# A change to a kernel

A Trainium2 kernel in raw Bass. Each change is traced through the code before it is run; then its result is given, and at the end why.

## The inputs

From the reference program:

~~~python
kernel_name = 'mk_gnn_ffn_d1_gnn_r8_116ae7'
~~~

The reference program's inputs, by name, type and shape:

~~~text
x: float32 [6250, 256]
src: int32 [100000]
dst: int32 [100000]
edge_attr_3: float32 [100000, 3]
L0_gnn_W: float32 [256, 256]
L0_gnn_a_src: float32 [8, 32]
L0_gnn_a_dst: float32 [8, 32]
L0_gnn_edge_W: float32 [256, 3]
L0_gnn_edge_b: float32 [256]
L0_gnn_bias: float32 [256]
L0_ffn_Wr: float32 [256, 8]
L0_ffn_br: float32 [8]
L0_ffn_ln_g: float32 [8, 256]
L0_ffn_ln_b: float32 [8, 256]
L0_ffn_W1: float32 [8, 256, 1024]
L0_ffn_b1: float32 [8, 1024]
L0_ffn_W2: float32 [8, 1024, 256]
L0_ffn_b2: float32 [8, 256]
~~~

## The kernel

This version passes the check below. Parts that the changes do not touch are left out, as marked.

~~~python
from contextlib import ExitStack
import concourse.bass as bass
from concourse import mybir
F32 = mybir.dt.float32
I32 = mybir.dt.int32
BF16 = mybir.dt.bfloat16
ALU = mybir.AluOpType
ACT = mybir.ActivationFunctionType
AX = mybir.AxisListType
ds = bass.ds
P = 128
PARTS = 3
N, IN, H, D, EF, E = 6250, 256, 8, 32, 3, 100000
X, HID, TOPK = 8, 1024, 2
HD = H * D
KH = IN // P
HW = H * (D + 1)
HS = HD + H
J = -(-N // P)
NP = J * P
GT = 7
GROUPS = J // GT
TILES = (2, 5, 7, 7, 7, 7, 7, 4, 3)
FIRST = [sum(TILES[:i]) for i in range(len(TILES) + 1)]
U = 2
UE = U * P
CS = 8
CT = CS * U
SLOTS = -(-(-(-E // UE) + J - 1) // CS) * CS
PAIRS = SLOTS - J + 1
T = PAIRS * U
NCH = SLOTS // CS
EP = T * P
R = 8
AF = PARTS * EF
AK = PARTS * AF + PARTS
assert AK <= 32
# ... lines 38 to 46 stand in the diff
assert MOE_TILES % 2
XS_TILES = MOE_TILES + 2
AHEAD = 3
LIST_TILES = MOE_TILES + AHEAD + 1
LN_EPS = 1e-5
BIG = 1.5e38
assert GROUPS * GT == J == FIRST[-1] and max(TILES) == GT and SLOTS % CS == 0 and RING % 2 == 0
H_AT = 0
# ... lines 55 to 58 left out
ACC_AT = W2_AT + W2_WORDS
ACC_WORDS = J * HS
B1_AT = ACC_AT
B1_WORDS = X * HID
REST_AT = ACC_AT + ACC_WORDS
ARENA = REST_AT + EA_WORDS + 2722
LOGITS_AT = ARENA - J * X
EX_AT = B1_AT + B1_WORDS
W2_LATE = 6
XB = 3
XB_AT = W2_AT
XB_END = W2_AT + W2_LATE * (HID // P) * IN
XT_AT = ACC_AT + 2 * KH * HID + 2 * HID
IOTA_WORDS = X + J + XS_TILES + LIST_TILES
IOTA_AT = LOGITS_AT - P - IOTA_WORDS
# ... lines 74 to 76 left out
def semaphores(nc, ctx, *names):
    return [ctx.enter_context(nc.semaphore(n)) for n in names]
def merge_stats(nc, dve, st, mv, turn, merged, var_made):
    nc.vector.tensor_tensor(mv[:, 0, :], st[:, :, 1], st[:, :, 4], ALU.add).then_inc(merged, 1)
    nc.vector.tensor_tensor(mv[:, 1, :], st[:, :, 1], st[:, :, 4], ALU.subtract).then_inc(merged, 1)
# ... lines 82 to 87 left out
def prepare(nc, c, d):
    with ExitStack() as ctx:
        (consts_made, zeros_made, w_loaded, small_loaded, hi_loaded, hi_made, val_in_psum, below_made, counted,
         j_made, t_made, t_moved, wa_made, wa_copied, stats, merged, var_made, sd_made, rs_made, xn_made,
         xT_made, xT_copied, h_made, h_copied, zeros_stored, tiles_gathered, rel_made, src_made, turned,
         turned_back, derived, links_made, cut, rests, split) = semaphores(
            nc, ctx, "p_consts", "p_zeros", "p_w", "p_small", "p_hi", "p_himade", "p_val", "p_below", "p_counted",
# ... lines 95 to 97 left out
        rows_stored, lists_stored, rel_stored, prev_loaded = c.rows_stored, c.lists_stored, c.rel_stored, c.prev_loaded
        x_loaded = semaphores(nc, ctx, "p_x0", "p_x1", "p_x2", "p_x3_on")
        class Region:
            def __init__(self, start, end):
                self.at, self.end = start, end
            def take(self, n, rows=slice(0, P)):
                self.at += n
                assert self.at <= self.end
                return c.arena[rows, self.at - n:self.at]
        work, lists = Region(H_AT + J * HS, ACC_AT), Region(ACC_AT, REST_AT)
# ... lines 108 to 112 left out
        rhs_h = work.take(KH * HS).rearrange("p (k n) -> p k n", k=KH)
        zeros = work.take(UE)
        below = work.take(PAIRS)
        slot_id, t_col, t_col_i, j_col, j_col_i = (work.take(SG) for _ in range(5))
# ... lines 117 to 121 left out
        hi_row, hi_tile, iota_t, val_row = (work.take(PAIRS, row) for _ in range(4))
        p_int, p_by32, p_by8 = (work.take(1) for _ in range(3))
        p_by32_f, p_by8_f, p_low = (work.take(1) for _ in range(3))
        bo_row, low_row = work.take(2 * 32), work.take(P)
        dst_rows, src_rows, rel, src_f, ea_rows = (lists.take(SG * n).rearrange("p (g e) -> p g e", g=SG) for n in (UE, UE, UE, UE, (EF + 1) * UE))
        link = lists.take(SG * UE)
        ends = lists.take(SG * 4).rearrange("p (g q) -> p g q", q=4)
        prev = lists.take(SG)
        PW = AF * UE // 2
        used = [x_all[:, b * EF * UE:(b + 1) * EF * UE] for b in range(2)]
        rest = [ap.rearrange("p (f k e) -> p f k e", f=EF, k=U) for ap in used]
        pieces = [(x_all[:, 2 * EF * UE:2 * EF * UE + PW] if g == SG - 1 else lists.take(PW)).bitcast(BF16).rearrange("p (j f k e) -> p j f k e", j=PARTS, f=EF, k=U)
                  for g in range(SG)]
        values = [ea_rows[:, g, :].rearrange("p (k f e) -> p f k e", k=U, f=EF + 1)[:, 0:EF] for g in range(SG)]
        FIRST = [16 + 6 * g for g in range(SG)]
        first_cut, second_cut = (1, 2, 4, 6), (3, 5, 7, 8)
        assert 2 * EF * UE + PW <= 2 * GT * IN
        h_parts = c.arena[:, REST_AT + EA_WORDS:REST_AT + EA_WORDS + GT * PARTS * HD // 2].bitcast(BF16).rearrange("p (k t n) -> p k t n", k=GT, t=PARTS)
        h_of = lambda i: h_all[:, i * GT * HS:(i + 1) * GT * HS].rearrange("p (k n) -> p k n", k=GT)[:, :, 0:HD]
        h_rest = lambda i: x_all[:, i * GT * IN:(i + 1) * GT * IN].rearrange("p (k n) -> p k n", k=GT)
        w_rows, w_rest, w_last = (work.take(HD) for _ in range(3))
        w_piece = work.take(HD // 2).bitcast(BF16)
        row32, past, part1, part2 = (work.take(1) for _ in range(4))
# ... lines 145 to 148 left out
        ps = c.psum
# ... lines 150 to 152 left out
        cuts = [(i, 0, GT) for i in range(GROUPS - 1)] + [(GROUPS - 1, 0, 4), (GROUPS - 1, 4, GT)]
        bank = lambda k: 2 if k == GT - 1 else k % 2
        block = ctx.enter_context(nc.Block())
        @block.gpsimd
        def _(pool):
# ... lines 158 to 163 left out
            pool.iota(slot_id, [[P, SG]], base=0, channel_multiplier=1, **ia).then_inc(consts_made, 1)
# ... lines 165 to 168 left out
            for g in range(SG):
# ... lines 170 to 173 left out
            for i in range(EARLY):
                pool.wait_ge(h_copied, (i + 1) * GT + 2)
                if i:
                    pool.wait_ge(c.parts_stored, 16 * i)
                pool.tensor_copy(h_parts[:, :, 0, :], h_of(i)).then_inc(split, 1)
                pool.wait_ge(split, 4 * i + 2)
                pool.tensor_copy(h_parts[:, :, 1, :], h_rest(i)).then_inc(split, 1)
        @block.sync
        def _(sp):
            with nc.allow_non_contiguous_dma(reason="last target of each edge pair"):
                sp.dma_start(hi_row.bitcast(I32), dst_pairs.rearrange("s e -> e s")[UE - 1:UE, :]).then_inc(hi_loaded, 16)
            for i in range(GROUPS):
# ... lines 186 to 193 left out
            with nc.allow_non_contiguous_dma(reason="column to row"):
# ... lines 195 to 197 left out
            def tables(n):
                i, k0, k1 = cuts[n]
                sp.wait_ge(h_copied, i * GT + k1 + 2)
                sp.dma_start(d.h_tab[(i * GT + k0) * P:(i * GT + k1) * P, :].rearrange("(k p) n -> p k n", p=P),
                             h_all[:, (i * GT + k0) * HS:(i * GT + k1) * HS].rearrange("p (k n) -> p k n", k=k1 - k0)).then_inc(rows_stored, 16)
# ... lines 203 to 206 left out
            def parts_of_rows(i):
                sp.wait_ge(split, 4 * i + 4)
                to = d.h_parts.rearrange("p (j n) t -> p j (n t)", j=J)[:, i * GT:(i + 1) * GT, 0:PARTS * HD]
                sp.dma_start(to, h_parts.rearrange("p k t n -> p k (t n)")).then_inc(c.parts_stored, 16)
            tables(0)
            tables(1)
            parts_of_rows(0)
            parts_of_rows(1)
            tables(2)
# ... lines 216 to 234 stand in the diff
                tables(n)
            sp.wait_ge(c.parts_stored, 16 * EARLY)
            sp.wait_ge(t_moved, 32)
            sp.wait_ge(small_loaded, 16 * 14)
        @block.scalar
        def _(act):
            act.sem_inc(h_copied, 2)
            act.dma_start(d.ew_flat.rearrange("f (h d) -> f h d", d=D), d.ew.rearrange("f (h d) -> f h d", d=D + 1)[:, :, 0:D]).then_inc(small_loaded, 16)
            act.dma_start(w_nat, d.W.rearrange("(k p) i -> p k i", p=P)).then_inc(w_loaded, 16)
            act.dma_start(a_bd, d.a_bd.rearrange("(k p) h -> p k h", p=P)).then_inc(w_loaded, 16)
            for k in range(KH):
                act.dma_start(rhs_h[:, k, 0:HD], d.WT[k * P:(k + 1) * P, :]).then_inc(w_loaded, 16)
            act.wait_ge(small_loaded, 16)
            act.wait_ge(zeros_made, 2)
            for r in range(4):
                act.dma_start(w_rows[32 * r:32 * r + PARTS * AF, :], d.ew_flat[0:EF, :].partition_broadcast(PARTS * PARTS)).then_inc(small_loaded, 16)
                act.dma_start(w_rows[32 * r + PARTS * AF:32 * r + AK, :], d.ew_flat[EF, :].partition_broadcast(PARTS)).then_inc(small_loaded, 16)
# ... lines 252 to 259 left out
            def take_xT(i, k):
                act.wait_ge(xT_made, i * GT + (k + 1))
                act.wait_ge(h_made, i * GT + (k + 1))
                nc.scalar.copy(xT[:, bank(k), :], ps[:, XT + bank(k), 0:IN]).then_inc(xT_copied, 1)
            def take_h(i, k):
                act.wait_ge(h_made, i * GT + (k + 3))
                nc.scalar.copy(h_all[:, ds((i * GT + k) * HS, HS)], ps[:, HB + bank(k), 0:HS]).then_inc(h_copied, 1)
            def turn_back(q):
                act.wait_ge(turned, q + 1)
                to = c.nrel[:, q * 4 * P:(q + 1) * 4 * P].rearrange("p (g s k) -> p g k s", s=P, k=U)
                of = ps[:, VAL + q, 0:4 * P].rearrange("p (g k s) -> p g k s", s=P, k=U)
                for g in range(2):
                    last = nc.scalar.activation(to[:, g], of[:, g], ACT.Copy, scale=-1.0)
                last.then_inc(turned_back, 1)
            def first_part(g):
                act.wait_ge(tiles_gathered, 16 * 3 * SG)
                act.wait_ge(xn_made, 2 * GT)
                nc.scalar.copy(pieces[g][:, 0], values[g]).then_inc(cut, 1)
            def second_part(g):
                act.wait_ge(rests, 2 * g + 1)
                nc.scalar.copy(pieces[g][:, 1], rest[g % 2]).then_inc(cut, 1)
            deviation(0)
            take_xT(0, 0)
            for i in range(GROUPS):
                for k in range(GT):
                    for g in range(SG):
# ... lines 286 to 291 left out
                    elif i + 1 < GROUPS:
                        take_xT(i + 1, 0)
                    take_h(i, k)
                    if k == 0 and i + 1 < GROUPS:
# ... lines 296 to 299 left out
        def _(pe):
# ... lines 301 to 319 left out
            def project(i, k):
                pe.wait_ge(xT_copied, i * GT + (k + 3))
                pe.wait_ge(h_copied, i * GT + (k + 1))
                for m in range(KH):
                    last = nc.tensor.matmul(ps[:, HB + bank(k), 0:HS], xT[:, bank(k), m * P:(m + 1) * P], rhs_h[:, m, :],
# ... lines 325 to 336 left out
            for i in range(GROUPS):
                for k in range(GT):
                    if k + 1 < GT:
                        turn(i, k + 1)
                    elif i + 1 < GROUPS:
# ... lines 342 to 348 left out
        def _(dve):
            def part_masks():
                nc.vector.scalar_tensor_tensor(row32, p_by32_f, -32.0, c.iota_p[:, :], ALU.mult, ALU.add).then_inc(derived, 1)
                dve.wait_ge(derived, 6)
                nc.vector.tensor_scalar(past, row32, float(PARTS * AF), None, ALU.is_ge).then_inc(derived, 1)
                dve.wait_ge(derived, 7)
                for n, mask in ((1, part1), (2, part2)):
                    nc.vector.scalar_tensor_tensor(mask, row32, float(n * AF), past, ALU.is_ge, ALU.subtract).then_inc(derived, 1)
                dve.wait_ge(derived, 9)
                for n, mask in ((1, part1), (2, part2)):
                    nc.vector.scalar_tensor_tensor(mask, row32, float(PARTS * AF + n), mask, ALU.is_ge, ALU.add).then_inc(derived, 1)
            def split_weights():
# ... lines 361 to 364 left out
                nc.vector.scalar_tensor_tensor(w_rest, w_piece, part1, w_rows, ALU.mult, ALU.subtract).then_inc(derived, 1)
# ... lines 366 to 368 left out
                nc.vector.scalar_tensor_tensor(w_last, w_piece, part2, w_rest, ALU.mult, ALU.subtract).then_inc(derived, 1)
# ... lines 370 to 395 left out
            def statistics(i, k):
                if k == 0:
                    dve.wait_ge(x_loaded[min(i, 3)], 16 if i < 3 else 16 * (GROUPS - 3))
# ... lines 399 to 406 left out
            def normalise(i, k):
                if i:
                    dve.wait_ge(xT_made, (i - 1) * GT + (k + 1))
                nc.vector.tensor_scalar(xn[:, k, :], x_all[:, (i * GT + k) * IN:(i * GT + k + 1) * IN], mv[:, 4, k:k + 1],
                                        rs[:, k:k + 1], ALU.subtract, ALU.mult).then_inc(xn_made, 1)
            tiles = rel.rearrange("p g (k e) -> p (g k) e", k=U)
            links = link.rearrange("p (t e) -> p t e", e=P)
            def targets_and_sources():
                dve.wait_ge(tiles_gathered, 16 * 3 * SG)
                dve.wait_ge(j_made, 2)
                nc.vector.tensor_tensor(rel, dst_rows.bitcast(I32), j_col.unsqueeze(2).to_broadcast([P, SG, UE]), ALU.subtract).then_inc(rel_made, 1)
                nc.vector.tensor_copy(src_f, src_rows.bitcast(I32)).then_inc(src_made, 1)
            def same_node():
# ... lines 420 to 422 left out
                for q in range(1, 4):
                    nc.vector.tensor_tensor(ends[:, :, q], rel[:, :, (0, 0, P - 1, P)[q]], rel[:, :, (0, P - 1, P, UE - 1)[q]], ALU.is_equal).then_inc(links_made, 1)
                dve.wait_ge(links_made, 2)
                nc.vector.tensor_scalar(links[:, :, 1:P], links[:, :, 1:P], -0.5, 2 * BIG, ALU.add, ALU.mult).then_inc(links_made, 1)
            def row_rest(i):
                dve.wait_ge(split, 4 * i + 1)
                nc.vector.tensor_tensor(h_rest(i), h_of(i), h_parts[:, :, 0, :], ALU.subtract).then_inc(split, 1)
            def last_of_rows(i):
                dve.wait_ge(split, 4 * i + 3)
                nc.vector.tensor_tensor(h_parts[:, :, 2, :], h_rest(i), h_parts[:, :, 1, :], ALU.subtract).then_inc(split, 1)
            def without_first(g):
# ... lines 434 to 436 left out
                nc.vector.tensor_tensor(rest[g % 2], values[g], pieces[g][:, 0], ALU.subtract).then_inc(rests, 1)
            def third_part(g):
                dve.wait_ge(cut, second_cut[g])
                dve.wait_ge(rests, 2 * g + 1)
                nc.vector.tensor_tensor(pieces[g][:, 2], rest[g % 2], pieces[g][:, 1], ALU.subtract).then_inc(rests, 1)
            def turn_back(q):
                dve.wait_ge(turned, 2 + q + 1)
                to = c.src[:, q * 4 * P:(q + 1) * 4 * P].rearrange("p (g s k) -> p g k s", s=P, k=U)
                of = ps[:, VAL + q, 0:4 * P].rearrange("p (g k s) -> p g k s", s=P, k=U)
                for g in range(2):
                    last = nc.vector.tensor_copy(to[:, g], of[:, g])
# ... lines 448 to 455 left out
            nc.vector.tensor_copy(rhs_h[:, :, HD:HS], ps[:, WA, 0:KH * H].rearrange("p (k h) -> p k h", k=KH)).then_inc(wa_copied, 1)
# ... lines 457 to 461 left out
            for g in range(SG):
# ... lines 463 to 468 left out
            dve.wait_ge(counted, SG)
            nc.vector.tensor_scalar(t_col, t_col, float(PAIRS - 1), None, ALU.min).then_inc(counted, 1)
            dve.wait_ge(counted, SG + 1)
            nc.vector.tensor_tensor(j_col, slot_id, t_col, ALU.subtract).then_inc(j_made, 1)
            nc.vector.tensor_copy(t_col_i.bitcast(I32), t_col).then_inc(t_made, 1)
            dve.wait_ge(j_made, 1)
            nc.vector.tensor_scalar(j_col_i.bitcast(I32), j_col, float(HS), None, ALU.mult).then_inc(t_made, 1)
            nc.vector.tensor_scalar(j_col, j_col, float(P), None, ALU.mult).then_inc(j_made, 1)
            for i in range(1, GROUPS):
                deviations(i)
                for k in range(GT):
                    for g in range(SG):
                        if i * GT + k == FIRST[g] + 15:
                            third_part(g)
# ... lines 483 to 491 stand in the diff
                if i + 1 < GROUPS:
                    merge(i + 1)
                if i == REL_AT:
                    targets_and_sources()
                if i == REL_AT + 1:
                    same_node()
            for q in range(2):
                turn_back(q)
            third_part(SG - 1)
# ... lines 501 to 503 left out
def load_words(nc, row, engine):
    _, values = nc.values_load_multi_w_load_instructions(
        row, engines=(engine,), min_val=0, max_val=(J - 1) * HS,
        skip_runtime_bounds_check_because="t(s) is capped at PAIRS - 1, and s - t(s) lies from 0 to J - 1 as targets lie below N")
    return values
def edges(nc, c, d):
    with ExitStack() as ctx:
        (hd_done, enc_done, red_done, agg_done, back_done, turned, chained, spread, factored, flipped) = semaphores(
            nc, ctx, "g_hd", "g_enc", "g_red", "g_agg", "g_back", "g_turned", "g_chained", "g_spread", "g_factored", "g_flipped")
        (split, relu_done, square_made, oh_made, red_taken, leaky_made, factor_made, exp_made, ex_made, first_kept) = semaphores(
            nc, ctx, "g_split", "g_relu", "g_square", "g_oh", "g_redtaken", "g_leaky", "g_factor", "g_exp", "g_ex", "g_first")
        (oht_made, prod_made, msg_made, acc_made, alpha_made, scanned, ends_made, chain_scanned, fall_made,
         joined, shifted, diag_made, scale_made, rescaled, cleared, ends_listed) = semaphores(
            nc, ctx, "g_oht", "g_prod", "g_msg", "g_acc", "g_alpha", "g_scanned", "g_ends", "g_cscanned", "g_fall",
            "g_joined", "g_shifted", "g_diag", "g_scale", "g_rescaled", "g_cleared", "g_endl")
        gathered = semaphores(nc, ctx, *[f"g_gat{k}" for k in range(GATS)])
# ... lines 520 to 526 stand in the diff
        def take(n, rows=slice(0, P)):
            nonlocal at
            at += n
# ... lines 530 to 538 stand in the diff
        rel = take(OT * 4 * UE).rearrange("p (b e) -> p b e", b=OT)
        ea = c.ea
        at = XB_AT + XB * GT * IN
        rows = take(RING * U * HS).rearrange("p (r k n) -> p r k n", r=RING, k=U)
        at, end = REST_AT + EA_WORDS, ARENA
        oh = take(OH * UE).rearrange("p (b k n) -> p b k n", b=OH, k=U)
        red = take(512)
        alpha, leaky, fwd, top, ex = (take(P) for _ in range(5))
# ... lines 547 to 555 left out
        ps = c.psum
        ENC, HDT, AGG = 0, 2, 4
        sm = lambda ch: 6 + ch % 2
        STEPS = SLOTS + LAG + 2
        def due(t, slots):
            ch = (t - slots) // CS - 1
            return [ch] if (t - slots) % CS == 0 and 0 <= ch < NCH else []
        ends = top[:, 0:P:P - 1]
        block = ctx.enter_context(nc.Block())
        def parts(ch):
            cut = min(CS, RING - ch * CS % RING)
            return [(0, cut)] + ([(cut, CS)] if cut < CS else [])
        def ring(ch, u0, u1):
            r0 = (ch * CS + u0) % RING
            return rows[:, r0:r0 + u1 - u0, :, :].rearrange("p r k n -> p (r k) n")
        @block.gpsimd
        def _(pool):
            pool.wait_ge(c.rows_stored, 16 * (GROUPS + 1))
            for s in range(SLOTS):
# ... lines 575 to 577 left out
                if s >= RING:
                    pool.wait_ge(agg_done, s - RING + 1)
                for k in range(U):
                    pool.indirect_dma_start(rows[:, s % RING, k, :], None, d.h_tab[:, :],
                                            bass.IndirectOffsetOnAxis(ap=c.src[:, s * U + k:s * U + k + 1], axis=0)).then_inc(gathered[half % GATS], 16)
        @block.sync
        def _(sp):
            def targets(half):
                if half >= OT:
                    sp.wait_ge(oht_made, half - OT + 1)
                sp.dma_start(rel[:, half % OT, :].rearrange("p (s e) -> p s e", e=UE), d.rel[1 + half * 4:1 + half * 4 + 4, :].partition_broadcast(P)
                             ).then_inc(rel_loaded[half % OT], 16)
# ... lines 590 to 603 stand in the diff
                for y in range(2):
                    pair = d.ea_slots[:, half * 4 + 2 * y:half * 4 + 2 * y + 2, :]
                    for x in range(2):
                        r = 32 * (2 * y + x)
                        sp.dma_start(ea[r:r + PARTS * AF, half % EB, :].rearrange("p (s e) -> p s e", e=UE), pair.partition_broadcast(PARTS)).then_inc(ea_loaded[half % EB], 16)
            def links(ch):
                if ch >= 2:
                    sp.wait_ge(shifted, ch - 1)
                sp.dma_start(link[:, ch % 2, 0:P], d.link[ch * CT:(ch + 1) * CT, :].unsqueeze(1).to_broadcast([CT, H, P])).then_inc(link_loaded[ch % 2], 16)
                sp.dma_start(chain_link[:, ch % 2, 0:2 * CT], d.ends[ch * 2 * CT:(ch + 1) * 2 * CT].partition_broadcast(H)).then_inc(link_loaded[ch % 2], 16)
            sp.wait_ge(c.lists_stored, 16 * SG)
            targets(0)
            attributes(0)
            nodes(0)
            targets(1)
            attributes(1)
            nodes(1)
            targets(2)
            attributes(2)
            sp.wait_ge(ends_listed, 2)
            sp.dma_start(d.ends.rearrange("(g p q) -> p g q", p=P, q=4), c.ends).then_inc(c.links_stored, 16)
            sp.wait_ge(c.links_stored, 32)
            links(0)
            links(1)
            for half in range(2, HALVES):
# ... lines 629 to 637 stand in the diff
            sp.wait_ge(alpha_made, 2 * NCH)
            for b in range(XB):
                sp.dma_start(c.x2[b][:, 0:TILES[b], :], d.x[FIRST[b] * P:FIRST[b + 1] * P, :].rearrange("(k p) i -> p k i", p=P)).then_inc(c.x_loaded[b], 16)
            w1 = c.arena[:, W1_AT:W1_AT + W1_WORDS].rearrange("p (k e n) -> p k e n", k=KH, e=X)
            for e in range(X):
                sp.dma_start(w1[:, :, e, :], d.W1[e].rearrange("(k p) n -> p k n", p=P)).then_inc(c.w1_loaded, 16)
        @block.scalar
# ... lines 645 to 655 stand in the diff
                    act.wait_ge(red_done, (g - RENC) // 4 + 1)
                nc.scalar.activation(renc[:, g % RENC, :, :], ps[:, ENC:ENC + 2, :], ACT.Relu).then_inc(relu_done, 1)
            def one_hot(a):
                if a >= OH:
                    act.wait_ge(agg_done, a - OH + 1)
                for k in range(U):
                    nc.scalar.activation(oh[:, a % OH, k, :], c.iota_row[:, :], ACT.Square, bias=c.nrel[:, a * U + k:a * U + k + 1]).then_inc(square_made, 1)
                act.wait_ge(square_made, U * (a + 1))
                nc.scalar.activation(oh[:, a % OH, :, :], oh[:, a % OH, :, :], ACT.Relu, bias=c.ones[:, 0:1], scale=-1.0).then_inc(oh_made, 1)
            def first_edge(ch):
                act.wait_ge(oht_made, 2 * ch + 1)
                nc.scalar.copy(first[:, ch % 4:ch % 4 + 1], oht[:, 2 * ch % OT, 0:1]).then_inc(first_kept, 1)
            def sums(ch):
                act.wait_ge(red_done, ch + 1)
                nc.scalar.copy(red, ps[:, sm(ch), :]).then_inc(red_taken, 1)
            def by_head(ch):
                act.wait_ge(turned, ch + 1)
                nc.scalar.copy(leaky, ps[:, sm(ch), 0:P]).then_inc(leaky_made, 1)
# ... lines 674 to 679 left out
            def weights(ch):
                act.wait_ge(flipped, ch + 1)
                for n, (u0, u1) in enumerate(parts(ch)):
                    last = nc.scalar.copy(ring(ch, u0, u1)[:, :, HD:HS], ps[:, sm(ch), P + u0 * U * H:P + u1 * U * H].rearrange("p (t h) -> p t h", h=H))
                last.then_inc(ex_made, 1)
            for t in range(STEPS):
                a = t - LAG
                for ch in due(t, 2):
                    sums(ch)
                for ch in due(t, 5):
                    by_head(ch)
                for ch in due(t, 9):
                    weights(ch)
                if t < SLOTS and t % 2 == 0:
# ... lines 694 to 703 stand in the diff
                    factor(ch)
                for ch in due(t, 8):
                    exponent(ch)
        @block.tensor
        def _(pe):
            def encode(g):
                half, y = divmod(g, 2)
                if y == 0:
                    pe.wait_ge(ea_loaded[half % EB], (half // EB + 1) * 4 * 16)
                if g:
                    pe.wait_ge(relu_done, g)
                for x in range(2):
                    parts_of = slice(32 * (2 * y + x), 32 * (2 * y + x) + AK)
                    last = nc.tensor.matmul(ps[:, ENC + x, :], c.ew[parts_of, x * P:(x + 1) * P], ea[parts_of, half % EB, :], start=True, stop=True)
                last.then_inc(enc_done, 1)
            def expand(s):
                half, u = divmod(s // 2 * 2, 4)
                x = s % 2
# ... lines 722 to 733 stand in the diff
                pe.wait_ge(prod_made, CS * (ch + 1))
                if ch >= 2:
                    pe.wait_ge(scale_made, ch - 1)
                for x in range(2):
                    for g in range(4):
                        last = nc.tensor.matmul(ps[32 * g:32 * g + 32, sm(ch), :], c.block_ones[:, x * 32:(x + 1) * 32], renc[:, (4 * ch + g) % RENC, x, :],
                                                start=(x == 0), stop=(x == 1))
                last.then_inc(red_done, 1)
            def aggregate(a):
# ... lines 743 to 746 left out
                for k in range(U):
                    last = nc.tensor.matmul(ps[:, AGG + a % 2, 0:HS], oh[:, a % OH, k, :], rows[:, a % RING, k, :], start=(k == 0), stop=(k == U - 1))
# ... lines 749 to 794 left out
        def _(dve):
            def select(half):
                dve.wait_ge(rel_loaded[half % OT], (half // OT + 1) * 16)
                if half >= OT:
                    dve.wait_ge(hd_done, 4 * (half - OT + 1))
                    dve.wait_ge(first_kept, (half - OT) // 2 + 1)
                else:
                    dve.wait_ge(c.rows_stored, 16 * EARLY)
                for u in range(0, 4, 2):
                    part = slice(u * UE, (u + 2) * UE)
                    last = nc.vector.tensor_scalar(oht[:, half % OT, part], rel[:, half % OT, part], c.iota_p[:, :], None, ALU.is_equal)
# ... lines 806 to 815 stand in the diff
                dve.wait_ge(hd_done, s + 1)
                part = renc[:, g % RENC, x, :]
                nc.vector.scalar_tensor_tensor(part, part, c.a_dst[:, x:x + 1], ps[:, HDT + x, :], ALU.add, ALU.mult).then_inc(prod_made, 1)
            def message(a):
                if a % CS == 0:
                    dve.wait_ge(ex_made, a // CS + 1)
                part = rows[:, a % RING, :, :]
                for k in range(U):
                    by_head = part[:, k, 0:HD].rearrange("p (h f) -> p h f", h=H)
                    last = nc.vector.tensor_tensor(by_head, by_head, part[:, k, HD:HS].unsqueeze(2).to_broadcast([P, H, D]), ALU.mult)
                last.then_inc(msg_made, 1)
            def clear_sums(k):
                if k == 0:
                    dve.wait_ge(c.lists_stored, 16 * SG)
# ... lines 830 to 840 stand in the diff
                if a % CS == 0 and a:
                    dve.wait_ge(rescaled, 2 * (a // CS))
                a_j = acc[:, ds(js[a % CS], HS)]
                nc.vector.tensor_tensor(a_j, a_j, ps[:, AGG + a % 2, 0:HS], ALU.add).then_inc(acc_made, 1)
            def logits(ch):
                dve.wait_ge(back_done, ch + 1)
                for half in (2 * ch, 2 * ch + 1):
                    dve.wait_ge(gathered[half % GATS], (half // GATS + 1) * 4 * U * 16)
                sums = ps[:, sm(ch), :].rearrange("p (m g r h) -> p g m r h", m=4, g=4, r=4)
                for u0, u1 in parts(ch):
                    g0, g1 = u0 // 2, u1 // 2
                    last = nc.vector.tensor_tensor(alpha[:, g0 * 4 * H:g1 * 4 * H].rearrange("p (g m h) -> p g m h", m=4, h=H), sums[:, g0:g1, :, 0, :],
                                                   ring(ch, u0, u1)[:, :, HD:HS].rearrange("p (g m) h -> p g m h", m=4), ALU.add)
# ... lines 854 to 868 left out
            def chain_tiles(ch):
# ... lines 870 to 879 left out
                nc.vector.tensor_scalar(fall, before, c_top[:, 0:1], 0.0, ALU.subtract, ALU.min).then_inc(fall_made, 1)
            def shift(ch):
# ... lines 882 to 888 left out
                nc.vector.tensor_tensor(ex, leaky, top, ALU.subtract).then_inc(shifted, 1)
            def fall_factors(ch):
                dve.wait_ge(factor_made, ch + 1)
                eye = c.ident[0:H, 0:H]
                nc.vector.scalar_tensor_tensor(diag, eye, fall, eye, ALU.mult, ALU.subtract).then_inc(diag_made, 1)
# ... lines 894 to 897 left out
            def rescale(ch, j):
                dve.wait_ge(scale_made, ch + 1)
                dve.wait_ge(acc_made, CS * ch)
                a_j = acc[:, ds(j, HD)].rearrange("p (h f) -> p h f", h=H)
                nc.vector.tensor_tensor(a_j, a_j, scale.unsqueeze(2).to_broadcast([P, H, D]), ALU.mult).then_inc(rescaled, 1)
                d_j = acc[:, ds(j + HD, H)]
                nc.vector.tensor_tensor(d_j, d_j, scale, ALU.mult).then_inc(rescaled, 1)
            nc.vector.memset(link[:, :, P:P + 1], -BIG).then_inc(cleared, 1)
            nc.vector.memset(chain_link[:, :, 2 * CT:2 * CT + 1], -BIG).then_inc(cleared, 1)
            nc.vector.memset(c_fwd, -BIG).then_inc(cleared, 1)
# ... lines 908 to 913 left out
            dve.wait_ge(cleared, 3)
            for t in range(STEPS):
# ... lines 916 to 920 left out
                if 0 <= a - 1 < SLOTS:
                    if (a - 1) % CS == 0:
                        js = load_words(nc, c.slot_j[0:1, a - 1:a - 1 + CS], mybir.EngineType.DVE)
                        if a > 1:
                            rescale((a - 1) // CS, js[0])
                    take_sums(a - 1, js)
                for ch in due(t, 3):
                    logits(ch)
                for ch in due(t, 5):
                    tile_ends(ch)
                for ch in due(t, 6):
                    chain_tiles(ch)
                for ch in due(t, 7):
                    shift(ch)
# ... lines 935 to 946 stand in the diff
                    select(t // CS * 2 + 2)
def attend(nc, c, d):
    with ExitStack() as ctx:
        (den_step, biased, mean_made, x2_made, stats, merged, var_made, sd_made, scale_made, xn_made, xT_made, xT_copied, logits_made, logits_copied) = semaphores(
            nc, ctx, "t_den", "t_biased", "t_mean", "t_x2", "t_stats", "t_merged", "t_var", "t_sd", "t_scale", "t_xn", "t_xT", "t_xTc", "t_lg", "t_lgc")
        x_loaded = c.x_loaded
        x2_stored, xn_stored = semaphores(nc, ctx, *[f"t_x2st{b}" for b in range(XB)]), semaphores(nc, ctx, "t_xnst0", "t_xnst1")
        acc = c.acc
        logits = c.arena[:, LOGITS_AT:LOGITS_AT + J * X]
        GW = GT * IN
        at, end = XB_AT + XB * GT * IN, XB_END
        def take(n):
            nonlocal at
            at += n
            assert at <= end
            return c.arena[:, at - n:at]
# ... lines 963 to 968 left out
        rs, shift, l_scale = (take(J) for _ in range(3))
        den = take(J * H).rearrange("p (k h) -> p k h", k=J)
        eps2 = take(1)
        at, end = REST_AT, LOGITS_AT
        att = take(GW)
        ps = c.psum
# ... lines 975 to 977 left out
        block = ctx.enter_context(nc.Block())
        @block.gpsimd
        def _(pool):
# ... lines 981 to 992 left out
        def _(sp):
# ... lines 994 to 1007 left out
        def _(act):
# ... lines 1009 to 1016 left out
            def take_xT(n):
# ... lines 1018 to 1020 left out
                nc.scalar.copy(xT[:, bank(n), :], ps[:, bank(n), 0:IN]).then_inc(xT_copied, 1)
# ... lines 1022 to 1039 left out
        def _(pe):
# ... lines 1041 to 1062 left out
        def _(dve):
            sums = acc.rearrange("p (k n) -> p k n", n=HS)
            def shares(n, k0, k1):
                nc.vector.tensor_scalar(den[:, k0:k1, :], sums[:, k0:k1, HD:HS], 1e-10, None, ALU.max).then_inc(den_step, 1)
# ... lines 1067 to 1071 left out
            def mean_of_rows(i):
# ... lines 1073 to 1075 left out
                nc.vector.tensor_tensor(att[:, 0:TILES[i] * IN].rearrange("p (k h f) -> p k h f", k=TILES[i], h=H),
                                        sums[:, tiles_of(i), 0:HD].rearrange("p k (h f) -> p k h f", h=H),
# ... lines 1078 to 1123 left out
def route(nc, c, d):
    with ExitStack() as ctx:
        (step, p_made, ranks, gates_made, list_step, rows_made, tiles_made, picked, listed) = semaphores(
            nc, ctx, "r_step", "r_p", "r_ranks", "r_gates", "r_lstep", "r_rows", "r_tiles", "r_picked", "r_listed")
        logits = c.arena[:, LOGITS_AT:LOGITS_AT + J * X]
        C = J * X
        at = EX_AT
        def take(n):
            nonlocal at
            at += n
            assert at <= LOGITS_AT
            return c.arena[:, at - n:at]
        same, score_, oh1, oh2, rest, total, before, tile_of = (take(C) for _ in range(8))
        top1, pick1, top2, pick2, gap, gate_sum = (take(J) for _ in range(6))
        tiles, upto, offset, count = (take(X) for _ in range(4))
# ... lines 1139 to 1145 left out
        assert at <= IOTA_AT
# ... lines 1147 to 1149 left out
        at = ACC_AT
        in_row = take(2 * ROWS * P).rearrange("p (b q n) -> p b q n", b=2, q=ROWS)
        in_tile, in_list = (take(2 * ROWS * LIST_TILES).rearrange("p (b q n) -> p b q n", b=2, q=ROWS) for _ in range(2))
        assert at <= XT_AT
# ... lines 1154 to 1156 left out
        ps = c.psum
        block = ctx.enter_context(nc.Block())
        @block.gpsimd
        def _(pool):
# ... lines 1161 to 1164 left out
        def _(sp):
# ... lines 1166 to 1173 left out
        def _(act):
# ... lines 1175 to 1184 left out
        def _(pe):
# ... lines 1186 to 1196 left out
        def _(dve):
# ... lines 1198 to 1213 left out
            nc.vector.tensor_tensor(gap, top2, top1, ALU.subtract).then_inc(step, 1)
# ... lines 1215 to 1221 left out
            nc.vector.tensor_tensor(before, before, ps[:, 1, 0:C], ALU.subtract).then_inc(step, 1)
# ... lines 1223 to 1232 left out
            nc.vector.tensor_tensor(offset, upto, tiles, ALU.subtract).then_inc(step, 1)
# ... lines 1234 to 1298 left out
def experts_of(nc, row, engine):
    _, values = nc.values_load_multi_w_load_instructions(
        row, engines=(engine,), min_val=0, max_val=X - 1, skip_runtime_bounds_check_because="route caps the table at X - 1")
    return values
def experts(nc, c, d):
    with ExitStack() as ctx:
        (b2_loaded, xT_made, xT_copied, w_copied, b1_turned, b1_made, up_done, gelu_done, down_done, sum_made, y_made, gate_done, idx_copied, table_loaded) = semaphores(
            nc, ctx, "e_b2", "e_xT", "e_xTc", "e_w", "e_b1t", "e_b1", "e_up", "e_gelu", "e_down", "e_sum", "e_y", "e_gate", "e_idx", "e_table")
        gate_loaded, y_stored = semaphores(nc, ctx, "e_gat0", "e_gat1"), semaphores(nc, ctx, "e_yst0", "e_yst1")
# ... lines 1308 to 1311 left out
        at = ACC_AT
        def take(n, rows=slice(0, P)):
            nonlocal at
            at += n
            assert at <= LOGITS_AT
            return c.arena[rows, at - n:at]
        w_now = take(2 * KH * HID).rearrange("p (b k n) -> p b k n", b=2, k=KH)
        hT = take(2 * HID).rearrange("p (b n) -> p b n", b=2)
        assert at == XT_AT
        at += 2 * IN
# ... lines 1322 to 1327 left out
        ps = c.psum
# ... lines 1329 to 1331 left out
        block = ctx.enter_context(nc.Block())
        @block.sync
        def _(sp):
            sp.dma_start(b2, d.b2.rearrange("e n -> (e n)").partition_broadcast(P)).then_inc(b2_loaded, 16)
        @block.gpsimd
        def _(pool):
            pool.sem_inc(gate_done, 1)
            def rows_of(index, b):
                pool.indirect_dma_start(xt[:, b, :], None, d.xn[:, :], bass.IndirectOffsetOnAxis(ap=index, axis=0)).then_inc(x_loaded[b], 16)
            def pass_gate():
                nc.gpsimd.tensor_tensor(c.gate[:, :], c.ones[0:1, 0:1], c.ones[0:1, 0:1], ALU.add).then_inc(gate_done, 1)
            def turn(i, b, rows=True):
# ... lines 1344 to 1355 left out
                elif not isinstance(i, int) or i:
# ... lines 1357 to 1376 left out
        def _(pe):
# ... lines 1378 to 1399 left out
            def tile(i, b, up_next=True, turn_next=True):
                e_now = experts_of(nc, c.tile_e[0:1, ds(i * 2 + b, 1)], mybir.EngineType.PE)[0]
                if up_next:
# ... lines 1403 to 1406 left out
                    elif not isinstance(i, int) or i:
# ... lines 1408 to 1416 left out
                for h in range(HC):
                    last = nc.tensor.matmul(ps[:, DOWN + b, 0:IN], hT[:, b, h * P:(h + 1) * P], w2[:, ds(e_now * (HC * IN) + h * IN, IN)],
# ... lines 1419 to 1427 left out
        def _(act):
# ... lines 1429 to 1431 left out
            def gelu(i, b):
                for n in range(2):
# ... lines 1434 to 1436 left out
                    elif n == 0 and (not isinstance(i, int) or i):
# ... lines 1438 to 1449 left out
        def _(dve):
            def weights(b, e):
                nc.vector.tensor_copy(b1_now[:, b, :], b1[:, ds(e * HC, HC)])
                for m in range(KH):
                    last = nc.vector.tensor_copy(w_now[:, b, m, :], w1[:, m, ds(e * HID, HID)])
                last.then_inc(w_copied, 1)
            def scale(b, e):
                for m in range(KH):
                    last = nc.vector.tensor_scalar(xT[:, b, m * P:(m + 1) * P], ps[:, XT + b, m * P:(m + 1) * P], c.ln_g[:, m, ds(e, 1)],
                                                   c.ln_b[:, m, ds(e, 1)], ALU.mult, ALU.add)
# ... lines 1460 to 1470 left out
            def tile(i, b, prepare_next=True):
# ... lines 1472 to 1474 left out
                nc.vector.tensor_copy(c.idx[:, b, 0:3], lists[:, ds((i * 2 + b) * 3, 3)]).then_inc(idx_copied, 1)
                if prepare_next:
                    e_now, e_after = experts_of(nc, c.tile_e[0:1, ds(i * 2 + b, 3)], mybir.EngineType.DVE)[0::2]
# ... lines 1478 to 1485 left out
                nc.vector.tensor_tensor(y[:, b, :], ps[:, DOWN + b, 0:IN], b2[:, ds(e_now * IN, IN)], ALU.add).then_inc(sum_made, 1)
# ... lines 1487 to 1495 left out
def program(nc, d):
    c = Chip()
    with ExitStack() as ctx:
        def sb(name, shape, dt=F32):
            return ctx.enter_context(nc.sbuf_tensor(name, shape, dt))
# ... lines 1501 to 1510 left out
        c.acc = c.arena[:, ACC_AT:ACC_AT + ACC_WORDS]
# ... lines 1512 to 1514 left out
        c.x_loaded = semaphores(nc, ctx, *[f"x_loaded{b}" for b in range(XB)])
        c.xt = c.arena[:, XT_AT:XT_AT + 2 * IN].rearrange("p (b i) -> p b i", b=2)
        c.x_taken = semaphores(nc, ctx, "x_taken0", "x_taken1")
        (c.iotas, c.gates_stored) = semaphores(nc, ctx, "iotas", "gates_stored")
        at = IOTA_AT
# ... lines 1520 to 1541 left out
        (c.consts_ready, c.w1_loaded, c.w2_loaded, c.b1_loaded) = semaphores(nc, ctx, "consts_ready", "w1_loaded", "w2_loaded", "b1_loaded")
        (c.rows_stored, c.lists_stored, c.links_stored, c.rel_stored, c.prev_loaded, c.parts_stored) = semaphores(
            nc, ctx, "rows_stored", "lists_stored", "links_stored", "rel_stored", "prev_loaded", "parts_stored")
        d.h_parts = nc.dram_tensor("h_parts", [P, J * HS, PARTS], BF16).ap()
        d.h_tab = nc.dram_tensor("h_tab", [NP, HS], F32)
        d.slot_j = nc.dram_tensor("slot_j_list", [SG * P], I32)
# ... lines 1548 to 1594 left out
~~~

## The check

Each version is built for the chip and then run in the instruction-level simulator with its race detector on. The run must end, and the outputs must be finite and agree with the reference within bounds. A version can fail by a data race, a semaphore race, a deadlock, NaN or inf, wrong values, a read of memory that it has not written, or a refusal by the build. The simulator fills memory that was never written with NaN and refuses most reads of bytes that still belong to an earlier tile. The race detector takes semaphore waits and drains, with what follows from them, as order. Queue order serves between TensorE's matmuls and transposes, except in the row-tile case below; on another engine it does not order a compute instruction's write after an earlier compute instruction's read, whatever the distance. It also counts as data races, when nothing orders them, two engines on one PSUM bank and 32-partition quadrant, reads included; two matmuls from different row tiles of one tiling mode into one bank and quadrant; and two Pool instructions in which different Q7 cores both read or both write the same 16 partitions, the cores being counted from each operand's start partition. A wait on an engine's compute instruction covers its earlier compute instructions. Most reads of SBUF or PSUM bytes last written under another tensor's name are refused, padding included.

## Change 1, to the kernel above

~~~diff
--- before.py
+++ after.py
@@ -38,9 +38,12 @@
 SG = -(-SLOTS // P)
 TS = SLOTS * U
 HALVES = 2 * NCH
-RING, RENC, HJ, OH, OT, EB = 20, 5, 8, 4, 3, 3
+RING, RENC, HJ, OH, OT, EB = 20, 5, 12, 4, 3, 3
+HJ_EARLY = 8
+CLEARED = (0, 1536, 3072, 4864, 6656, 8448, 9944, 11440)
+CLEARED_AT = (8, 9, 22, 23, 24, 25, 26, 27)
 LAG = 2 * CS + 2
-EARLY = 5
+EARLY = 2
 EA_WORDS = EB * 512 // 2
 GATS = 6
 MOE_TILES = (TOPK * NP + X * (P - 1)) // P
@@ -216,19 +219,16 @@
             sp.wait_ge(rel_made, 1)
             sp.dma_start(d.rel[1:1 + SG * P, :].rearrange("(g p) e -> p g e", p=P), rel).then_inc(rel_stored, 16)
             attributes(0)
-            parts_of_rows(2)
             tables(3)
             sp.wait_ge(rel_stored, 16)
             sp.wait_ge(zeros_stored, 64)
             with nc.allow_non_contiguous_dma(reason="last target of the slot before"):
                 sp.dma_start(prev, d.rel[0:SG * P, UE - 1:UE].rearrange("(g p) e -> p (g e)", p=P)).then_inc(prev_loaded, 16)
             attributes(1)
-            parts_of_rows(3)
             tables(4)
             sp.wait_ge(links_made, 6)
             sp.dma_start(d.link.rearrange("(g p k) e -> p g (k e)", p=P, k=U), link.rearrange("p (g e) -> p g e", g=SG)).then_inc(c.links_stored, 16)
             attributes(2)
-            parts_of_rows(4)
             tables(5)
             attributes(3)
             for n in range(6, len(cuts)):
@@ -483,9 +483,9 @@
                         if i * GT + k == FIRST[g] + 9:
                             without_first(g)
                     normalise(i, k)
-                    if k == 2 and i >= 2:
+                    if k == 2 and i - 2 in range(EARLY):
                         row_rest(i - 2)
-                    if k == 5 and i >= 2:
+                    if k == 5 and i - 2 in range(EARLY):
                         last_of_rows(i - 2)
                     if i + 1 < GROUPS:
                         statistics(i + 1, k)
@@ -520,7 +520,7 @@
         rel_loaded = semaphores(nc, ctx, *[f"g_rel{b}" for b in range(OT)])
         ea_loaded = semaphores(nc, ctx, *[f"g_ea{b}" for b in range(EB)])
         link_loaded = semaphores(nc, ctx, "g_link0", "g_link1")
-        hj_loaded = semaphores(nc, ctx, "g_hj0", "g_hj1")
+        hj_loaded = semaphores(nc, ctx, "g_hj0", "g_hj1", "g_hj2")
         h_all = c.h_all
         acc = c.acc
         at, end = H_AT, H_AT + EARLY * GT * HS
@@ -530,9 +530,14 @@
             assert at <= end
             return c.arena[rows, at - n:at]
         oht = take(OT * 4 * UE // 2).bitcast(BF16).rearrange("p (b e) -> p b e", b=OT)
-        hj = take(HJ * PARTS * HD // 2).bitcast(BF16).rearrange("p (b n) -> p b n", b=HJ)
         h_rest = take(GT * HD).rearrange("p (k n) -> p k n", k=GT)
-        h_parts = take(GT * PARTS * HD // 2).bitcast(BF16).rearrange("p (k t n) -> p k t n", k=GT, t=PARTS)
+        at, end = H_AT + EARLY * GT * HS, H_AT + 5 * GT * HS
+        hj_late = take(HJ * PARTS * HD // 2).bitcast(BF16).rearrange("p (b n) -> p b n", b=HJ)
+        at, end = ACC_AT + 3 * SG * UE, ACC_AT + CLEARED[5]
+        h_parts = [take(GT * PARTS * HD // 2).bitcast(BF16).rearrange("p (k t n) -> p k t n", k=GT, t=PARTS) for _ in range(2)]
+        at, end = ACC_AT + 9 * SG * UE + 5 * SG, ACC_AT + ACC_WORDS
+        hj_early = take(HJ_EARLY * PARTS * HD // 2).bitcast(BF16).rearrange("p (b n) -> p b n", b=HJ_EARLY)
+        hj = lambda s: hj_early[:, s % HJ_EARLY, :] if s < 2 * HJ_EARLY else hj_late[:, s % HJ, :]
         h_of = lambda i: h_all[:, i * GT * HS:(i + 1) * GT * HS].rearrange("p (k n) -> p k n", k=GT)[:, :, 0:HD]
         at, end = H_AT + J * HS, ACC_AT
         renc = take(RENC * 2 * 512).rearrange("p (b x e) -> p b x e", b=RENC, x=2)
@@ -590,14 +595,19 @@
             def nodes(half):
                 js = load_words(nc, c.slot_j[0:1, half * 4:half * 4 + 4], mybir.EngineType.SP)
                 sp.wait_ge(c.parts_stored, 16 * (min(half * 4 + 3, J - 1) // GT + 1))
-                if half >= 2:
+                if half in (2, 3):
                     sp.wait_ge(hd_done, 4 * (half - 1))
+                if 4 <= half < 7:
+                    sp.wait_ge(c.rows_stored, 16 * 5)
+                    sp.wait_ge(split, 4 * (5 - EARLY))
+                if half >= 7:
+                    sp.wait_ge(hd_done, 4 * (half - 2))
                 for u in range(4):
-                    sp.dma_start(hj[:, (half * 4 + u) % HJ, :].rearrange("p (n t) -> p n t", t=PARTS), d.h_parts[:, ds(js[u], HD), :]).then_inc(hj_loaded[half % 2], 16)
+                    sp.dma_start(hj(half * 4 + u).rearrange("p (n t) -> p n t", t=PARTS), d.h_parts[:, ds(js[u], HD), :]).then_inc(hj_loaded[half % 3], 16)
             def parts_of_rows(i):
                 sp.wait_ge(split, 4 * (i - EARLY) + 4)
                 to = d.h_parts.rearrange("p (j n) t -> p j (n t)", j=J)[:, i * GT:(i + 1) * GT, 0:PARTS * HD]
-                sp.dma_start(to, h_parts.rearrange("p k t n -> p k (t n)")).then_inc(c.parts_stored, 16)
+                sp.dma_start(to, h_parts[i % 2].rearrange("p k t n -> p k (t n)")).then_inc(c.parts_stored, 16)
             def attributes(half):
                 if half >= EB:
                     sp.wait_ge(enc_done, 2 * (half - EB + 1))
@@ -629,9 +639,14 @@
                 if half + 1 < HALVES:
                     attributes(half + 1)
                     targets(half + 1)
-                if half in (3, 5):
-                    parts_of_rows(EARLY + (half - 3) // 2)
-                nodes(half)
+                if half in range(2, GROUPS):
+                    parts_of_rows(half)
+                if 4 <= half < HALVES - 1:
+                    nodes(half + 1)
+                elif half < 4:
+                    nodes(half)
+                if half == 3:
+                    nodes(4)
                 if half % 2 == 0 and half >= 4:
                     links(half // 2)
             sp.wait_ge(hd_done, SLOTS)
@@ -645,11 +660,14 @@
         def _(act):
             def first_of_rows(i):
                 if i > EARLY:
-                    act.wait_ge(c.parts_stored, 16 * i)
-                nc.scalar.copy(h_parts[:, :, 0, :], h_of(i)).then_inc(split, 1)
+                    act.wait_ge(split, 4 * (i - EARLY))
+                if i == EARLY + 1:
+                    act.wait_ge(c.links_stored, 16)
+                act.wait_ge(c.parts_stored, 16 * max(EARLY, i - 1))
+                nc.scalar.copy(h_parts[i % 2][:, :, 0, :], h_of(i)).then_inc(split, 1)
             def second_of_rows(i):
                 act.wait_ge(split, 4 * (i - EARLY) + 2)
-                nc.scalar.copy(h_parts[:, :, 1, :], h_rest).then_inc(split, 1)
+                nc.scalar.copy(h_parts[i % 2][:, :, 1, :], h_rest).then_inc(split, 1)
             def relu(g):
                 act.wait_ge(enc_done, g + 1)
                 if g >= RENC:
@@ -694,10 +712,10 @@
                     relu(t // 2)
                 if t < SLOTS and t % CS == 1:
                     first_edge(t // CS)
-                if t in (1, 9):
-                    first_of_rows(EARLY + t // CS)
-                if t in (4, 12):
-                    second_of_rows(EARLY + t // CS)
+                if t // 4 < GROUPS - EARLY and t % 4 == 0:
+                    first_of_rows(EARLY + t // 4)
+                if t // 4 < GROUPS - EARLY and t % 4 == 2:
+                    second_of_rows(EARLY + t // 4)
                 if 0 <= a + 2 < SLOTS:
                     one_hot(a + 2)
                 for ch in due(t, 7):
@@ -722,12 +740,12 @@
                 if u == 0 and x == 0:
                     pe.wait_ge(oht_made, half + 1)
                 if u == 0 and x == 0:
-                    pe.wait_ge(hj_loaded[half % 2], (half // 2 + 1) * 4 * 16)
+                    pe.wait_ge(hj_loaded[half % 3], (half // 3 + 1) * 4 * 16)
                 if s >= 2:
                     pe.wait_ge(prod_made, s - 1)
                 for y in range(2):
                     for n in range(PARTS):
-                        last = nc.tensor.matmul(ps[:, HDT + x, y * UE:(y + 1) * UE], hj[:, (s // 2 * 2 + y) % HJ, n * HD + x * P:n * HD + (x + 1) * P],
+                        last = nc.tensor.matmul(ps[:, HDT + x, y * UE:(y + 1) * UE], hj(s // 2 * 2 + y)[:, n * HD + x * P:n * HD + (x + 1) * P],
                                                 oht[:, half % OT, (u + y) * UE:(u + y + 1) * UE], start=(n == 0), stop=(n == PARTS - 1))
                 last.then_inc(hd_done, 1)
             def reduce(ch):
@@ -806,10 +824,10 @@
                 last.then_inc(oht_made, 1)
             def row_rest(i):
                 dve.wait_ge(split, 4 * (i - EARLY) + 1)
-                nc.vector.tensor_tensor(h_rest, h_of(i), h_parts[:, :, 0, :], ALU.subtract).then_inc(split, 1)
+                nc.vector.tensor_tensor(h_rest, h_of(i), h_parts[i % 2][:, :, 0, :], ALU.subtract).then_inc(split, 1)
             def last_of_rows(i):
                 dve.wait_ge(split, 4 * (i - EARLY) + 3)
-                nc.vector.tensor_tensor(h_parts[:, :, 2, :], h_rest, h_parts[:, :, 1, :], ALU.subtract).then_inc(split, 1)
+                nc.vector.tensor_tensor(h_parts[i % 2][:, :, 2, :], h_rest, h_parts[i % 2][:, :, 1, :], ALU.subtract).then_inc(split, 1)
             def product(s):
                 g, x = divmod(s, 2)
                 dve.wait_ge(relu_done, g + 1)
@@ -830,11 +848,15 @@
                     dve.wait_ge(c.links_stored, 32)
                     dve.wait_ge(c.rel_stored, 16)
                     dve.wait_ge(ends_listed, 2)
-                n = ACC_WORDS // CS
-                nc.vector.memset(acc[:, k * n:(k + 1) * n], 0.0).then_inc(cleared, 1)
+                if k == 2:
+                    dve.wait_ge(c.parts_stored, 16 * GROUPS)
+                    dve.wait_ge(hd_done, 2 * HJ_EARLY)
+                nc.vector.memset(acc[:, CLEARED[k]:(*CLEARED, ACC_WORDS)[k + 1]], 0.0).then_inc(cleared, 1)
             def take_sums(a, js):
                 if a == 0:
-                    dve.wait_ge(cleared, 3 + CS)
+                    dve.wait_ge(cleared, 3 + 2)
+                if a == CLEARED[2] // HS:
+                    dve.wait_ge(cleared, 3 + len(CLEARED))
                 dve.wait_ge(agg_done, a + 1)
                 if a:
                     dve.wait_ge(acc_made, a)
@@ -935,12 +957,12 @@
                     fall_factors(ch)
                 for ch in due(t, 10):
                     node_scale(ch)
-                if t in (2, 10):
-                    row_rest(EARLY + t // CS)
-                if t in (5, 13):
-                    last_of_rows(EARLY + t // CS)
-                if CS <= t < 2 * CS:
-                    clear_sums(t - CS)
+                if t // 4 < GROUPS - EARLY and t % 4 == 1:
+                    row_rest(EARLY + t // 4)
+                if t // 4 < GROUPS - EARLY and t % 4 == 3:
+                    last_of_rows(EARLY + t // 4)
+                if t in CLEARED_AT:
+                    clear_sums(CLEARED_AT.index(t))
                 if t % CS == 0 and CS <= t < SLOTS:
                     select(t // CS * 2 + 1)
                 if t % CS == 4 and t + 4 < SLOTS:
~~~

### Trace

1. Hunks in order.
 - Constants: HJ 8→12, HJ_EARLY, CLEARED, CLEARED_AT, EARLY 5→2.
 - prepare, sync: three parts_of_rows calls go.
 - prepare, vector: splits only for groups 0 and 1.
 - edges: third hj_loaded semaphore; oht and h_rest stay at H_AT; hj_late, two h_parts and hj_early get new places.
 - nodes: new waits. parts_of_rows: h_parts[i % 2].
 - Sync loop: parts for halves 2..6, nodes one half ahead.
 - Scalar first/second_of_rows: new waits, at t%4 of 0 and 2.
 - Tensor expand: hj_loaded[half % 3], hj(...).
 - Vector: row_rest/last_of_rows at t%4 of 1 and 3; clears in eight uneven pieces; take_sums waits changed.

2. Sizes. J=49, SLOTS=440, SG=4, HS=264, GT=7, NCH=55, HALVES=110. oht 1536 + h_rest 1792 = 3328 ≤ 2·7·264 = 3696. hj_late is 12·384 = 4608 from 3696, ending at 8304 ≤ 9240. Relative to ACC_AT, h_parts starts at 3072 and takes 2·2688, ending at 8448 = CLEARED[5] exactly. hj_early starts at 9216+20 = 9236 and takes 3072, ending at 12308 ≤ 12936. All asserts hold.

3. Old tenants of the ACC region: dst_rows 0..1024, src_rows ..2048, rel ..3072, src_f ..4096, ea_rows ..8192, link ..9216, ends ..9232, prev ..9236, pieces 0-2 ..12692. hj_early lies on pieces only; the sync queue passes `sp.wait_ge(c.lists_stored, 16 * SG)` before nodes(0). The body of prepare's attributes() is left out, but the clears already lean on that count. ends and prev are not touched.

4. h_parts[0] is 3072..5760, over src_f and ea_rows; their printed readers are engine instructions of the previous block, and the gathers into them were waited for (`tiles_gathered, 16 * 3 * SG`). h_parts[1] is 5760..8448 and covers link's 8192..8448, which a DMA stores. Could the scalar engine overwrite it early? Its first use is i=3, where `if i == EARLY + 1: act.wait_ge(c.links_stored, 16)` stands. A second increment on links_stored (ends) can be in flight on the same sync queue; whether on silicon 16 could be a mixture is not traced here. The passing kernel has the same pattern in rows_stored ≥ 80 of 128, so the detector accepted that shape; some risk stays.

5. The split chain. first(2) at t=0 needs parts_stored 32, which prepare's sync stream waits for. row_rest t=1 (split 1), second t=2 (2), last t=3 (3). first(3) at t=4 waits split 4, so no two increments compete. h_parts reuse: first(4) waits parts_stored 48 (group 2 stored), first(5) 64, first(6) 80. h_rest is rewritten only after the split 4 wait, which follows both of its readers. Closed for all five groups, ending at t=19 with split 20.

6. hj slots. Slots 0-15 use hj_early: halves 2 and 3 wait hd_done 4 and 8, freeing slots 0-3 and 4-7. Half 4 is slots 16-19 → late 4-7; half 5 → 8-11; half 6 → 0-3; half 7 → 4-7 again, waiting hd_done 20, all of slots 16-19. In general hd_done 4(half−2) covers half−3. The three first late halves write over h_all groups 2-4: `rows_stored, 16 * 5` covers tables 0-4, `split, 4 * (5 - EARLY)` = 12 covers the reads of groups 2, 3, 4. Groups 5 and 6 begin at 9240, beyond hj_late.

7. Does the three-way hj_loaded give a semaphore race? nodes(3) on semaphore 0 follows hd_done 8, past the tensor queue's half 0 wait. nodes(4): sync has already seen hd_done 8, so half 1 is past. nodes(5) has no hd_done wait, but split 12 comes from vector's t=11, after products that waited for hd_done beyond slot 8, where the half 2 wait stands (the call of product is in left-out lines; one per step is what the schedule implies). nodes(6) follows parts_of_rows(5), split 16, likewise past slot 12. nodes(7) waits hd_done 20. Values (half//3+1)·64 match four DMAs per turn.

8. Deadlock, by hand. Sync half 2: attributes(3) enc_done 2, targets(3), parts(2) split 4, nodes(2). Half 3: parts(3) split 8, nodes(3) parts_stored 48, nodes(4) split 12. The last blocks sync until vector t=11; steps through 11 need slots to about 12, held by nodes(3), and targets(4), attributes(4) are issued. logits(0) needs only gathers and earlier work. Half 4: parts(4) split 12, nodes(5) parts_stored 64, links(2) shifted 1 at t=15. first(6) at t=16 needs parts_stored 80, issued before that links wait. Half 5: parts(5) split 16, nodes(6). Half 6: attributes(7) enc_done 10, parts(6) split 20 at t=19, nodes(7), links(3) shifted 2 at t=23. clear_sums(2) at t=22 needs parts_stored 112, issued before links(3). No cycle. A later trip, half 8: nodes(9) hd_done 28, links(4) at t=31, with slots to 39 loaded. Half 108 calls nodes(109), half 109 none: every half once.

9. Rows read before stored? A slot s has j = s − t(s) ≤ s. nodes(3) reads j ≤ 15, group 2, waits 48; nodes(8) j ≤ 35, group 5, waits 96; from nodes(10), 112. Matches.

10. Clears. t=8 and 9 clear 0..3072 after lists, links 32, rel and ends waits. t=22..27 clear the rest after parts_stored 112 and hd_done 16, which covers h_parts' DMA reads, vector's own reads through split 20, and tensor's reads of hj_early. take_sums(0) at t=19 needs cleared 5 = 3+2. Slots 0-10 touch at most 11·264 = 2904 ≤ 3072. Slot 11 could reach 3168; it waits cleared 11 = 3+8, with the last clear at t=27 and slot 11 at t=30. rescale at t=27 uses j ≤ 8, inside the cleared part.

11. oht and h_rest lie in groups 0 and 1; select waits rows_stored 16·EARLY = 32, tables 0 and 1. prepare's stores of groups 0-1 end before edges by parts_stored 32. In prepare, splits reach 8; left-out lines of without_first may wait on split, but only groups 0 and 1 share x_all with rest and pieces, so 8 suffices. Operands keep their engines and dtypes.

12. Weighing: no fault found. The riskiest new access is hj_late over h_all groups 2-4, closed by the rows_stored 80 and split 12 waits; the next is h_parts[1] over link, closed by links_stored 16. Remaining doubt rests on left-out lines and on count waits with later DMAs in flight. The forecast is that it passes.

Verdict before the run: it passes the check (chance of passing: 83 in 100).

### Result

The version failed with a semaphore race.

~~~text
SemaphoreRace: SP (I-4582) waits for semaphore $116 parts_stored >= 48, which can be met by SP (I-4531) (incremented it to 48) and also by SP (I-4571) (incremented it to 64): on hardware the wait may pass after either.
~~~

## Trying a fix

The sync queue's wait for `parts_stored` 48 is in `nodes(3)`: 16 * (15 // 7 + 1). Groups 0 to 2 are meant, but `parts_of_rows(3)` was issued just before and brings 64. It waits only for split 8; with two buffers, `first_of_rows(3)` reaches that on 32. So the stores of groups 2 and 3 can be in flight together, and 48 can be a mixture. The `h_parts[i % 2]` scheme with `16 * max(EARLY, i - 1)` set it off. `nodes(5)` has the same slip at 64. Each store has to follow the landing of the previous one; a wait in `parts_of_rows` serves all readers. Waits on less than the full count stand also in `links_stored` 16, against the ends store, and in the partial `rows_stored` counts 80 and 32.

~~~diff
--- before.py
+++ after.py
@@ -599,5 +599,5 @@
                     sp.wait_ge(hd_done, 4 * (half - 1))
                 if 4 <= half < 7:
-                    sp.wait_ge(c.rows_stored, 16 * 5)
+                    sp.wait_ge(c.rows_stored, 16 * (GROUPS + 1))
                     sp.wait_ge(split, 4 * (5 - EARLY))
                 if half >= 7:
@@ -607,4 +607,5 @@
             def parts_of_rows(i):
                 sp.wait_ge(split, 4 * (i - EARLY) + 4)
+                sp.wait_ge(c.parts_stored, 16 * i)
                 to = d.h_parts.rearrange("p (j n) t -> p j (n t)", j=J)[:, i * GT:(i + 1) * GT, 0:PARTS * HD]
                 sp.dma_start(to, h_parts[i % 2].rearrange("p k t n -> p k (t n)")).then_inc(c.parts_stored, 16)
@@ -632,4 +633,5 @@
             attributes(2)
             sp.wait_ge(ends_listed, 2)
+            sp.wait_ge(c.links_stored, 16)
             sp.dma_start(d.ends.rearrange("(g p q) -> p g q", p=P, q=4), c.ends).then_inc(c.links_stored, 16)
             sp.wait_ge(c.links_stored, 32)
@@ -818,5 +820,5 @@
                     dve.wait_ge(first_kept, (half - OT) // 2 + 1)
                 else:
-                    dve.wait_ge(c.rows_stored, 16 * EARLY)
+                    dve.wait_ge(c.rows_stored, 16 * (GROUPS + 1))
                 for u in range(0, 4, 2):
                     part = slice(u * UE, (u + 2) * UE)
~~~

Every increment of `parts_stored` past 16 * i now follows the counted ones, so the waits of `nodes` and `first_of_rows` are unambiguous. The ends store likewise follows the link store, and both row waits take the full count of 128. The added waits name DMAs already issued, so no cycle arises, and no space is taken. What remains is a second fault that the first hid, such as `hj_loaded` order or a left-out reader of the reused lists. Chance of passing: 82 in 100.

The patched version passed the check.

The run confirms that the named race is gone; the patched version was not run on a chip. `sp.wait_ge(c.parts_stored, 16 * i)` cures it and gives up overlap between stores. The `links_stored` and `rows_stored` hunks add order that no message asked for; none was tested alone. `select` now awaits all eight table stores. By reading alone, restoring `16 * i` in `first_of_rows` would serve too, but would end the double-buffering. The words "Each store has to follow the landing of the previous one" are too strict: a semaphore for each buffer, with `nodes` waiting on both, could also make the counts unambiguous. That was not run.

## Why change 1 failed

The deciding rule is on the Trainium skill's DMA page: two DMAs in flight on one semaphore can together fill a lower count before the earlier has landed.

In the passing kernel `act.wait_ge(c.parts_stored, 16 * i)` stood before group 6's split, prepare's `pool.wait_ge(c.parts_stored, 16 * i)` before those of groups 1 to 4, and prepare's closing `sp.wait_ge(c.parts_stored, 16 * EARLY)` before group 5's store. So the stores were serialised.

Data on a chip could be harmed: the scalar engine's wait for 48 before first(4) could pass while group 2's store still reads `h_parts[0]`. The named wait guards the loads of `nodes(3)`, which could read rows of group 2 before they have landed. Neither effect was run.

The trace in hindsight. Step 9 went wrong: "nodes(3) reads j ≤ 15, group 2, waits 48" ended in "Matches". It compared counts with groups and assumed that 48 meant that group 2 had landed, without listing the stores in flight, although step 8 itself had written their order down.

Step 5 is false in the same way: "first(4) waits parts_stored 48 (group 2 stored)" does not follow while group 3's store may be adding increments. Step 6 makes the same inference in "covers tables 0-4", and step 11 in "tables 0 and 1". In the printed lines all eight table stores are issued before these waits, so the counts 80 and 32 do not by themselves name those tables. Other waits may order them, and the failing run names neither wait. Step 7 asked the semaphore question of `hj_loaded` alone.

Step 4 named the very mechanism for `links_stored`, then set it aside with "the detector accepted that shape". That pass proves nothing about another semaphore whose order may come from elsewhere. The failing run does not name `links_stored`. The patched version keeps the scalar wait for 16 and orders the ends store after the link store. The removed line `act.wait_ge(c.parts_stored, 16 * i)` in the diff showed that serialisation had been dropped.

To carry over. When a change adds DMAs to a counting semaphore or loosens a wait that serialised them, as double-buffering did here, check every wait on less than the full count. Each DMA increment that the wait does not count must be ordered after the wait or after the increments that it counts, unless what the waiting engine has already waited for shows that the counted ones have landed.
